# A change to a kernel

A Trainium2 kernel in raw Bass. Each change is traced through the code before it is run; then its result is given, and at the end why.

## The inputs

From the reference program:

~~~python
kernel_name = 'mk_gnn_preln_d4_gnn_r16_25f08c'
~~~

The reference program's inputs, by name, type and shape:

~~~text
x: float32 [6250, 256]
src: int32 [100000]
dst: int32 [100000]
edge_attr_128: float32 [100000, 128]
edge_type_16: int32 [100000]
edge_weight: float32 [100000]
node_vec1: float32 [6250, 1]
node_vec1_n2: float32 [6250, 1]
L0_gnn_weight: float32 [256, 256]
L0_gnn_b: float32 [256]
L1_gnn_z_in: float32 [512, 256]
L1_gnn_z_out: float32 [512, 256]
L1_gnn_W_cent: float32 [1, 256]
L1_gnn_b_cent: float32 [256]
L1_gnn_W_vor: float32 [1, 256]
L1_gnn_b_vor: float32 [256]
L1_gnn_W_sum: float32 [128, 256]
L1_gnn_b_sum: float32 [256]
L2_gnn_wq: float32 [256, 256]
L2_gnn_bq: float32 [256]
L2_gnn_wk: float32 [256, 256]
L2_gnn_bk: float32 [256]
L2_gnn_wv: float32 [256, 256]
L2_gnn_bv: float32 [256]
L2_gnn_ws: float32 [256, 256]
L2_gnn_bs: float32 [256]
L2_gnn_we: float32 [1, 1]
L2_gnn_be: float32 [1]
L2_gnn_g1: float32 [256]
L2_gnn_b1: float32 [256]
L2_gnn_g2: float32 [256]
L2_gnn_b2: float32 [256]
L2_gnn_w_ff1: float32 [256, 512]
L2_gnn_b_ff1: float32 [512]
L2_gnn_w_ff2: float32 [512, 256]
L2_gnn_b_ff2: float32 [256]
L3_gnn_relvectors: float32 [16, 256]
L3_gnn_w_ih: float32 [768, 256]
L3_gnn_w_hh: float32 [768, 256]
L3_gnn_b_ih: float32 [768]
L3_gnn_b_hh: float32 [768]
~~~

## The kernel

This version passes the check below. Parts that the changes do not touch are left out, as marked.

~~~python
from contextlib import ExitStack
import concourse.bass as bass
from concourse import mybir
F32 = mybir.dt.float32
BF16 = mybir.dt.bfloat16
I32 = mybir.dt.int32
U16 = mybir.dt.uint16
ALU = mybir.AluOpType
ACT = mybir.ActivationFunctionType
AX = mybir.AxisListType
SP_E, PE_E, DVE_E = mybir.EngineType.SP, mybir.EngineType.PE, mybir.EngineType.DVE
P = 128
NODES, D = 6250, 256
EDGES, ED = 100000, 128
BLOCKS = -(-NODES // P)
# ... lines 16 to 20 left out
TILES = -(-(-(-EDGES // P) + BLOCKS) // (2 * UNROLL)) * 2 * UNROLL
# ... lines 22 to 28 left out
NW = D + ED + 1
DW = D + 16
# ... lines 31 to 34 left out
DEG_MAX = 511
EPS = 1e-5
DC = D // P
class Counter:
    def __init__(self, eng, sem, n=0):
        self.eng, self.sem, self.n = eng, sem, n
    def mark(self, ins):
        ins.then_inc(self.sem, 1)
        self.n = self.n + 1
        return ins
    def wait(self):
        self.eng.wait_ge(self.sem, self.n)
    def link(self, ins):
        self.mark(ins)
        self.wait()
def own_wait(eng, sem, value):
    eng.wait_ge(sem, value)
    eng.nop(nofuse=True)
# ... lines 53 to 70 left out
def row_stats(nc, d, stats, t):
    s = stats
    d.mark(nc.vector.tensor_tensor(t["msum"][:], s[:, :, 1], s[:, :, 4], ALU.add))
    d.mark(nc.vector.tensor_tensor(t["mdif"][:], s[:, :, 1], s[:, :, 4], ALU.subtract))
    d.link(nc.vector.tensor_tensor(t["m2"][:], s[:, :, 2], s[:, :, 5], ALU.add))
    d.link(nc.vector.scalar_tensor_tensor(out=t["mdif"][:], in0=t["mdif"][:], scalar=0.25, in1=t["mdif"][:],
                                          op0=ALU.mult, op1=ALU.mult))
    d.link(nc.vector.scalar_tensor_tensor(out=t["m2"][:], in0=t["m2"][:], scalar=1.0 / D, in1=t["mdif"][:],
                                          op0=ALU.mult, op1=ALU.add))
    return nc.vector.tensor_scalar(t["vare"][:], t["m2"][:], EPS, None, ALU.add)
def build(nc, A, OUT):
    with ExitStack() as whole:
        def sem(name):
            return nc.alloc_semaphore(name=name)
        def sb(ctx, name, shape, dt=F32):
            return ctx.enter_context(nc.sbuf_tensor(name, shape, dt))
        def ps(ctx, name, shape, dt=F32):
            bank = ctx.enter_context(nc.psum_tensor(name, [P, BANK // mybir.dt.size(dt)], dt))
            n = 1
            for s in shape[1:]:
                n *= s
            if len(shape) == 2:
                return bank[0:shape[0], 0:n]
            return bank[0:shape[0], 0:n].rearrange("p (a b) -> p a b", a=shape[1])
        def dram(name, shape, dt=F32):
            return nc.dram_tensor(name, shape, dt, kind="Internal").ap()
# ... lines 97 to 104 left out
        c["ident"] = sb(whole, "ident", [P, P])
# ... lines 106 to 119 left out
            env["nodes"] = sb(mid, "nodes", [P, BLOCKS, NW])
# ... lines 121 to 127 left out
def prepare(env):
    nc, A, c, sb, ps, sem = (env[k] for k in ("nc", "A", "c", "sb", "ps", "sem"))
    by_dst, table_rows, src_records = env["by_dst"], env["table_rows"], env["src_records"]
    HALF = 8
# ... lines 132 to 136 left out
    with nc.cleanup_on_exit(), ExitStack() as ctx:
        X = sb(ctx, "X", [P, BLOCKS, D])
        H = sb(ctx, "H0", [P, BLOCKS, D])
# ... lines 140 to 167 left out
        first = sb(ctx, "first", [P, BLOCKS])
# ... lines 169 to 180 left out
        stats = sb(ctx, "stats", [P, BLOCKS, 6])
        rs = {n: sb(ctx, n, [P, BLOCKS]) for n in ("msum", "mdif", "m2", "vare")}
        vare = rs["vare"]
        half = sb(ctx, "half", [P, BLOCKS])
        rstd = sb(ctx, "rstd", [P, BLOCKS])
        nmr = sb(ctx, "nmr", [P, BLOCKS])
# ... lines 187 to 204 left out
        dve, stats_ready, rstd_ready = sem("prep_dve"), sem("stats_ready"), sem("rstd_ready")
# ... lines 206 to 225 left out
        with nc.Block() as block:
# ... lines 227 to 391 left out
                        last = nc.tensor.transpose(p_win[:, n, :], windows_f[:, n, :], c["ident"][:])
                    last.then_inc(win_turned, 1)
            @block.vector
            def _(ve):
# ... lines 396 to 403 left out
                d.mark(nc.vector.tensor_scalar(c["ident"][:], c["iota"][:], c["pidx"][:, 0:1], None, ALU.is_equal))
# ... lines 405 to 479 left out
                n0 = d.n
# ... lines 481 to 487 left out
                nc.vector.scalar_tensor_tensor(out=nmr[:], in0=rs["msum"][:], scalar=-0.5, in1=rstd[:],
                                               op0=ALU.mult, op1=ALU.mult).then_inc(rstd_ready, 1)
# ... lines 490 to 534 left out
def source_sums(env):
    nc, c, sb, ps, sem = (env[k] for k in ("nc", "c", "sb", "ps", "sem"))
    acc = env["nodes"]
    R = UNROLL
    LAG = 2
    with nc.cleanup_on_exit(), ExitStack() as ctx:
# ... lines 541 to 546 left out
        blk = sb(ctx, "s_blk", [1, TILES], I32)
# ... lines 548 to 555 left out
        summed, added = sem("s_summed"), sem("s_added")
        with nc.Block() as block:
# ... lines 558 to 575 left out
            def _(ac):
                ac.wait_ge(cleared, 2)
                with ac.Fori(0, TURNS) as g:
                    for k in range(R):
                        ac.wait_ge(rec_in[k], g * 16 + 16)
                        nc.scalar.activation(idx[:, k:k + 1], rec[:, k, DST:DST + 1], ACT.Copy).then_inc(idx_ready, 1)
                        nc.scalar.activation(loc[:, k:k + 1], rec[:, k, SRC:SRC + 1], ACT.Identity,
                                             bias=nbase[:, bass.ds(g * R + k, 1)]).then_inc(loc_ready, 1)
# ... lines 584 to 592 left out
            def _(pe):
                def turn(g, opening):
                    for k in range(R):
                        pe.wait_ge(hot_ready, g * (2 * R) + 2 * k + 2)
                        pe.wait_ge(row_in[k], g * 16 + 16)
                        if not opening or k >= 4:
                            pe.wait_ge(added, g * R + (k - 4 + 1))
# ... lines 600 to 606 left out
            def _(ve):
                nc.vector.memset(acc[:], 0.0).then_inc(cleared, 1)
                ve.wait_ge(tables, 48)
                nc.vector.tensor_scalar(nbase[:], blk_all[:], -float(P), None, ALU.mult).then_inc(cleared, 1)
                ve.wait_ge(cleared, 2)
                def hots(g, k):
# ... lines 613 to 615 left out
                    nc.vector.tensor_scalar(hotw[:, k, :], c["iota"][:], loc[:, k:k + 1], rec[:, k, WGT:WGT + 1],
                                            ALU.is_equal, ALU.mult).then_inc(hot_ready, 1)
                def add(t, k, b):
                    ve.wait_ge(summed, t + 1)
                    ve.wait_ge(added, t)
                    s = acc[:, bass.ds(b, 1), :]
                    nc.vector.tensor_tensor(s, s, sums[k % 4][:, 0:NW].rearrange("p (a b) -> p a b", a=1),
                                            ALU.add).then_inc(added, 1)
                def turn(g, opening):
                    lo = 0 if opening else g * R - LAG
                    n = R - LAG if opening else R
                    _, blocks = nc.values_load_multi_w_load_instructions(
                        blk[0:1, bass.ds(lo, n)], engines=(DVE_E,), min_val=0, max_val=BLOCKS - 1,
# ... lines 629 to 634 left out
                with ve.Fori(1, TURNS) as g:
                    turn(g, False)
                _, blocks = nc.values_load_multi_w_load_instructions(
                    blk[0:1, TILES - LAG:TILES], engines=(DVE_E,), min_val=0, max_val=BLOCKS - 1,
                            skip_runtime_bounds_check_because=BLOCK_RANGE)
                for k in range(LAG):
                    add(TILES - LAG + k, R - LAG + k, blocks[k])
def rows_view(ap, i, n=1):
    return ap[bass.ds(i * P, n * P), :].rearrange("(i p) d -> p i d", p=P)
def layers_0_and_1(env):
    nc, A, c, sb, ps, sem = (env[k] for k in ("nc", "A", "c", "sb", "ps", "sem"))
# ... lines 646 to 651 stand in the diff
        wq = sb(ctx, "wq", [P, DC, D])
        wk = sb(ctx, "wk", [P, DC, D])
        wqT = sb(ctx, "wqT", [P, DC, D])
        wkT = sb(ctx, "wkT", [P, DC, D + 1])
        bq = sb(ctx, "bq", [P, DC])
        bqs = sb(ctx, "bqs", [P, DC, P])
        qk = sb(ctx, "qk", [P, DC, D + 1])
        qkb = sb(ctx, "qkb", [P, D + 1])
        b0 = sb(ctx, "b0", [P, D])
        bsum = sb(ctx, "bsum", [P, D])
        gate = sb(ctx, "gate", [2, 2, D])
        nodes = sb(ctx, "node_vecs", [2, 2, TB * P])
        deg_f = sb(ctx, "deg_f", [P, 2, BLOCKS])
        deg = sb(ctx, "deg", [P, 2, BLOCKS], I32)
# ... lines 666 to 698 stand in the diff
        def kchunks(ap):
            return ap.rearrange("(k p) d -> p k d", p=P)
        def blk(i):
            return bass.ds(i, 1)
        def flat(t):
            return t.rearrange("p a d -> p (a d)")
        with nc.Block() as block:
            @block.sync
            def _(sp):
                for t, a in ((wq, kchunks(A["L2_gnn_wq"])), (wk, kchunks(A["L2_gnn_wk"])),
                             (w0, kchunks(A["L0_gnn_weight"]))):
                    sp.dma_start(t[:], a).then_inc(loaded, 16)
                sp.dma_start(wsum[:], A["L1_gnn_W_sum"]).then_inc(loaded, 16)
                sp.dma_start(bq[:], A["L2_gnn_bq"].rearrange("(k p) -> p k", p=P),
                             allow_slow_non_contiguous=True).then_inc(loaded, 16)
                sp.dma_start(wkT[:, :, D], A["L2_gnn_bk"].rearrange("(k p) -> p k", p=P),
                             allow_slow_non_contiguous=True).then_inc(loaded, 16)
                sp.dma_start(b0[:], row("L0_gnn_b").broadcast_to([P, D])).then_inc(loaded, 16)
                sp.dma_start(bsum[:], row("L1_gnn_b_sum").broadcast_to([P, D])).then_inc(loaded, 16)
                for n, (w, b) in enumerate((("L1_gnn_W_cent", "L1_gnn_b_cent"), ("L1_gnn_W_vor", "L1_gnn_b_vor"))):
                    sp.dma_start(gate[0:1, n, :], A[w]).then_inc(loaded, 16)
# ... lines 720 to 777 stand in the diff
                for n, (t, k) in enumerate((t, k) for t in (wq, wk) for k in range(DC)):
                    if n >= 2:
                        pe.wait_ge(prep, n - 1)
                    for j in range(DC):
                        last = nc.tensor.transpose(p_t[n % 2][:, j, :], t[:, k, j * P:(j + 1) * P], c["ident"][:])
                    last.then_inc(prep_t, 1)
                pe.wait_ge(prep, 4)
                pe.wait_ge(bq_ready, 1)
                for k in range(DC):
                    for j in range(DC):
                        last = nc.tensor.matmul(p_o[k][:, 0:D + 1], wqT[:, j, k * P:(k + 1) * P], wkT[:, j, :],
                                                start=j == 0, stop=j == DC - 1)
                    last.then_inc(prep_t, 1)
                for j in range(DC):
                    last = nc.tensor.matmul(p_g[0][:, 0:D + 1], bqs[:, j, :], wkT[:, j, :], start=j == 0, stop=j == DC - 1)
# ... lines 793 to 970 stand in the diff
    R = 2 * UNROLL
    H = UNROLL
    FAR = 2.0 ** 101
    LOWEST = -1e30
    FAR_T, HOT_T, ASK, DOT, MASK, MASK_T, MAX, LOOK, EXP, SUM, ADD = range(1, 12)
    AHEAD = 4
    with nc.cleanup_on_exit(), ExitStack() as ctx:
# ... lines 978 to 994 left out
        p_hot = ps(ctx, "a_p_hot", [P, P])
        p_q = [ps(ctx, f"a_p_q{k}", [P, D + 1]) for k in range(2)]
        p_m = [ps(ctx, f"a_p_m{k}", [P, P]) for k in range(2)]
        p_l = ps(ctx, "a_p_l", [P, 1])
        p_s = [ps(ctx, f"a_p_s{k}", [P, D + 1]) for k in range(2)]
        names = ("loaded", "ones", "begun", "idx_ready", "far_ready", "odd_far_ready", "hot_turned", "hotT_ready", "asked",
                 "dotted", "scored", "masked", "mask_turned", "maxed", "mnew", "dropped", "m_kept", "faded",
                 "looked_up", "m_negated", "part_ready", "summed", "added")
        S = {n: sem("a_" + n) for n in names}
        row_in = [sem(f"a_row_in{k}") for k in range(R)]
        with nc.Block() as block:
            @block.sync
            def _(sp):
                sp.dma_start(web[:, 0:1], A["L2_gnn_we"].broadcast_to([P, 1])).then_inc(S["loaded"], 16)
                sp.dma_start(web[:, 1:2], A["L2_gnn_be"].rearrange("(a b) -> a b", a=1).broadcast_to([P, 1])
                             ).then_inc(S["loaded"], 16)
                sp.wait_ge(S["loaded"], 32)
            @block.gpsimd
            def _(gp):
                nc.gpsimd.memset(row[:], 1.0).then_inc(S["ones"], 1)
                gp.wait_ge(S["ones"], 1)
                def gather(i, k, opening, g):
# ... lines 1017 to 1025 left out
            def _(ac):
# ... lines 1027 to 1033 left out
                def make_far(i, k, opening, g):
                    if k % 2 == 0:
                        return
                    nc.scalar.activation(far[:, k % H, :], c["iota"][:], ACT.Square, bias=c["dloc"][:, bass.ds(i, 1)],
                                         scale=-1.0).then_inc(S["odd_far_ready"], 1)
# ... lines 1039 to 1041 left out
                def mask(i, k, opening, g):
                    ac.wait_ge(S["scored"], i + 1)
                    nc.scalar.activation(masked[:, k % H, :], far[:, k % H, :], ACT.Identity, scale=-FAR,
                                         bias=score[:, k % H:k % H + 1]).then_inc(S["masked"], 1)
                def exponents(i, k, opening, g):
# ... lines 1047 to 1052 left out
                    nc.scalar.activation(part[:, k % H, :], masked[:, k % H, :], ACT.Exp,
                                         bias=mneg[:, k % H:k % H + 1]).then_inc(S["part_ready"], 1)
# ... lines 1055 to 1069 left out
                    nc.tensor.transpose(p_hot, far[:, k % H, :], c["ident"][:]).then_inc(S["hot_turned"], 1)
# ... lines 1071 to 1081 left out
                    nc.tensor.transpose(p_m[k % 2], masked[:, k % H, :], c["ident"][:]).then_inc(S["mask_turned"], 1)
# ... lines 1083 to 1138 left out
                def add(i, k, opening, g):
                    b = blocks[(k + ADD) % R]
                    ve.wait_ge(S["summed"], i + 1)
                    ve.wait_ge(S["faded"], i + 1)
                    ve.wait_ge(S["added"], i)
                    s = acc[:, bass.ds(b, 1), 0:D + 1].rearrange("p a d -> p (a d)")
                    nc.vector.scalar_tensor_tensor(out=s, in0=s, scalar=fade[:, k % H:k % H + 1], in1=p_s[k % 2],
                                                   op0=ALU.mult, op1=ALU.add).then_inc(S["added"], 1)
# ... lines 1147 to 1149 left out
def relation_sums(env):
    nc, c, sb, ps, sem = (env[k] for k in ("nc", "c", "sb", "ps", "sem"))
    acc = env["sums"]
    R = UNROLL
    LAG = 2
    with nc.cleanup_on_exit(), ExitStack() as ctx:
# ... lines 1156 to 1159 left out
        idx_ready, hot_ready, summed, added, cleared = (sem("r_" + n) for n in ("idx_ready", "hot_ready", "summed", "added", "cleared"))
# ... lines 1161 to 1209 left out
                def add(i, k, opening, g):
                    b = blocks[LAG + (k + LAG) % R - LAG]
                    ve.wait_ge(summed, i + 1)
                    ve.wait_ge(added, i)
                    s = acc[:, bass.ds(b, 1), :].rearrange("p a d -> p (a d)")
                    nc.vector.tensor_tensor(s, s, p_s[k % 4], ALU.add).then_inc(added, 1)
                in_turns(ve, TILES, R, (LAG, add), (0, hots), begin=load_blocks)
def layer_2(env):
    nc, A, c, sb, ps, sem = (env[k] for k in ("nc", "A", "c", "sb", "ps", "sem"))
    sums = env["sums"]
    val = env["nodes"]
    TB = TURN_BLOCKS
# ... lines 1222 to 1225 left out
    PEELED = -(-(H3 + TB) // TB)
    AHEAD = 3
# ... lines 1228 to 1235 left out
        xin = sb(ctx, "e_xin", [P, TB, D])
        staged = sb(ctx, "e_staged", [P, 2, D])
        turned = sb(ctx, "e_turned", [P, 2, 2 * DC, P])
# ... lines 1239 to 1245 left out
        half = sb(ctx, "e_half", [P, 1])
        inv, coef = (sb(ctx, "e_" + n, [P, BLOCKS]) for n in ("inv", "coef"))
        st, mv, rstd, nmr = (sb(ctx, "e_" + n, [P, 3, TB, w]) for n, w in (("st", 6), ("mv", 2), ("rstd", 1), ("nmr", 1)))
        p_t = ps(ctx, "e_p_t", [P, 2 * DC, P])
        p_ty = ps(ctx, "e_p_ty", [P, DC, P])
        p_o = [ps(ctx, f"e_p_o{k}", [P, D]) for k in range(2)]
# ... lines 1252 to 1256 left out
        S = {n: sem("e_" + n) for n in names}
        stated, averaged, with_eps, rooted, scaled = ([sem(f"e_{n}{m}") for m in range(3)]
                                                      for n in ("stated", "averaged", "with_eps", "rooted", "scaled"))
# ... lines 1260 to 1262 left out
        LOADS = 5 + len(vec)
# ... lines 1264 to 1267 left out
        def blk(i):
            return bass.ds(i, 1)
        def flat(t):
            return t.rearrange("p a d -> p (a d)")
# ... lines 1272 to 1304 left out
                def scale(m):
                    def step(i, k, opening, g):
                        own_wait(gp, averaged[m], i + 1)
                        nc.gpsimd.tensor_scalar(mv[:, m, k, 1:2], mv[:, m, k, 1:2], EPS, None, ALU.add).then_inc(with_eps[m], 1)
                        own_wait(gp, with_eps[m], i + 1)
                        nc.gpsimd.tensor_tensor(rstd[:, m, k, :], mv[:, m, k, 1:2], half[:], ALU.pow).then_inc(rooted[m], 1)
                        own_wait(gp, rooted[m], i + 1)
                        nc.gpsimd.tensor_scalar(nmr[:, m, k, :], mv[:, m, k, 0:1], rstd[:, m, k, :], -1.0,
                                                ALU.mult, ALU.mult).then_inc(scaled[m], 1)
                    return step
# ... lines 1315 to 1325 left out
                        nc.tensor.transpose(p_t[:, j, :], staged[:, k % 2, j * P:(j + 1) * P], c["ident"][:])
                        last = nc.tensor.transpose(p_t[:, DC + j, :], hin[:, k, j * P:(j + 1) * P], c["ident"][:])
# ... lines 1328 to 1342 left out
                        last = nc.tensor.transpose(p_ty[:, j, :], y[:, k % 2, j * P:(j + 1) * P], c["ident"][:])
# ... lines 1344 to 1365 left out
                def stage(i, k, opening, g):
                    if not opening or k >= 2:
                        ac.wait_ge(S["turned"], i - 1)
                    nc.scalar.activation(staged[:, k % 2, :], flat(sums[:, blk(i), 0:D]), ACT.Copy,
                                         scale=inv[:, blk(i)]).then_inc(S["staged"], 1)
# ... lines 1371 to 1376 left out
                    def step(i, k, opening, g):
                        if not opening or k >= 2:
                            ac.wait_ge(S[used], i - 1)
                        own_wait(ac, scaled[m], i + 1)
                        nc.scalar.activation(slots[:, k % 2, :], flat(val[:, blk(i), 0:D]), ACT.Identity,
                                             bias=nmr[:, m, k, :], scale=rstd[:, m, k, :]).then_inc(S[out], 1)
# ... lines 1383 to 1413 left out
                def value(i):
                    return flat(val[:, blk(i), 0:D])
# ... lines 1416 to 1423 left out
                def statistics(m, ready):
                    def step(i, k, opening, g):
                        own_wait(ve, S[ready], i + 1)
                        nc.vector.bn_stats(st[:, m, k, :], value(i)).then_inc(stated[m], 1)
                    return step
                def average(m):
                    def step(i, k, opening, g):
                        own_wait(ve, stated[m], i + 1)
                        nc.vector.bn_aggr(mv[:, m, k, :], st[:, m, k, :]).then_inc(averaged[m], 1)
                    return step
# ... lines 1434 to 1463 left out
    nc, A, c, sb, ps, sem = (env[k] for k in ("nc", "A", "c", "sb", "ps", "sem"))
    sums, x3, out = env["sums"], env["nodes"], env["OUT"]
    TB = TURN_BLOCKS
# ... lines 1467 to 1477 left out
        staged = sb(ctx, "g_staged", [P, 2, DW])
        turned = sb(ctx, "g_turned", [P, 2, 2 * DC, P])
# ... lines 1480 to 1484 left out
        p_t = [ps(ctx, f"g_p_t{k}", [P, 2 * DC, P]) for k in range(2)]
# ... lines 1486 to 1490 left out
        S = {n: sem("g_" + n) for n in names}
        h_in = [sem(f"g_h_in{k}") for k in range(TB)]
        stored = [sem(f"g_stored{k}") for k in range(TB)]
        def blk(i):
            return bass.ds(i, 1)
        def flat(t):
            return t.rearrange("p a d -> p (a d)")
# ... lines 1498 to 1534 left out
                                last = nc.tensor.transpose(p_t[n % 2][:, j * 2 + q, :], wraw[w][:, r + q, j * P:(j + 1) * P], c["ident"][:])
# ... lines 1536 to 1539 left out
                    last = nc.tensor.transpose(p_t[0][:, j, 0:RELS], rel[:, j * P:(j + 1) * P], c["ident"][0:RELS, 0:RELS])
# ... lines 1541 to 1554 left out
                        nc.tensor.transpose(p_t[k % 2][:, j, :], staged[:, k % 2, j * P:(j + 1) * P], c["ident"][:])
                        nc.tensor.transpose(p_t[k % 2][:, DC + j, :], hin[:, k, j * P:(j + 1) * P], c["ident"][:])
                    if not opening or k >= 1:
                        pe.wait_ge(S["copied"], i * 2)
                    nc.tensor.transpose(p_y, staged[:, k % 2, D:DW], c["ident"][:]).then_inc(S["turned"], 1)
# ... lines 1560 to 1593 left out
                def stage(i, k, opening, g):
                    if not opening or k >= 2:
                        ac.wait_ge(S["turned"], i - 1)
                    nc.scalar.activation(staged[:, k % 2, :], flat(sums[:, blk(i), :]), ACT.Copy).then_inc(S["staged"], 1)
                def copy_turned(i, k, opening, g):
                    ac.wait_ge(S["turned"], i + 1)
                    if not opening or k >= 2:
                        ac.wait_ge(S["n_in"], i - 1)
                    nc.scalar.activation(turned[:, k % 2, :, :], p_t[k % 2], ACT.Copy).then_inc(S["copied"], 1)
                    nc.scalar.activation(typT[0:RELS, k % 2, :], p_y, ACT.Copy).then_inc(S["copied"], 1)
# ... lines 1604 to 1615 left out
                nc.vector.tensor_tensor(b_ih[:, 0:2 * D], b_ih[:, 0:2 * D], b_hh[:, 0:2 * D], ALU.add).then_inc(S["bias"], 1)
# ... lines 1617 to 1634 left out
                    nc.vector.tensor_tensor(v, r, v, ALU.add).then_inc(S["done"], 1)
# ... lines 1636 to 1642 left out
    arrays, A = {}, {}
    for name, value in inputs.items():
        a = np.ascontiguousarray(value)
        arrays["in_" + name] = a
        A[name] = nc.dram_tensor("in_" + name, a.shape, mybir.dt.from_np(a.dtype), kind="ExternalInput").ap()
# ... lines 1648 to 1651 left out
~~~

## The check

Each version is built for the chip and then run in the instruction-level simulator with its race detector on. The run must end, and the outputs must be finite and agree with the reference within bounds. A version can fail by a data race, a semaphore race, a deadlock, NaN or inf, wrong values, a read of memory that it has not written, or a refusal by the build. The simulator fills memory that was never written with NaN and refuses most reads of bytes that still belong to an earlier tile. The race detector takes semaphore waits and drains, with what follows from them, as order. Queue order serves between TensorE's matmuls and transposes, except in the row-tile case below; on another engine it does not order a compute instruction's write after an earlier compute instruction's read, whatever the distance. It also counts as data races, when nothing orders them, two engines on one PSUM bank and 32-partition quadrant, reads included; two matmuls from different row tiles of one tiling mode into one bank and quadrant; and two Pool instructions in which different Q7 cores both read or both write the same 16 partitions, the cores being counted from each operand's start partition. A wait on an engine's compute instruction covers its earlier compute instructions. Most reads of SBUF or PSUM bytes last written under another tensor's name are refused, padding included.

## Change 1, to the kernel above

~~~diff
--- before.py
+++ after.py
@@ -646,6 +646,10 @@
     acc = env["nodes"]
     TB = TURN_BLOCKS
     SCALE = float(D) ** -0.5
+    STAGE, TURN, COPY, TIMES_W, X1, SCALE1, NORM1, X2, SCALE2, H2, TURN_H, COPY_H, TIMES_QK, Q = range(14)
+    GATE_ARGS, GATES, ADD_Z, ADD_GATES = X1, SCALE1, SCALE1, NORM1
+    PEELED = -(-(Q + TB) // TB)
+    AHEAD = 4
     with nc.cleanup_on_exit(), ExitStack() as ctx:
         w0 = sb(ctx, "w0", [P, DC, D])
         wsum = sb(ctx, "wsum", [P, D])
@@ -666,33 +670,32 @@
         deg_slot = sb(ctx, "deg_slot", [P, 2, TB], I32)
         xin = sb(ctx, "xin", [P, TB, D])
         z = sb(ctx, "z", [P, TB, 2, D])
-        turned = sb(ctx, "turned", [P, 2, DC, P])
-        staged = sb(ctx, "staged", [P, 2, D])
+        turned = sb(ctx, "turned", [P, 2, DC + 1, P])
+        staged = sb(ctx, "staged", [P, 2, D + ED])
         sig = sb(ctx, "sig", [P, 2, 2 * D])
+        added = sb(ctx, "added_terms", [P, TB, D])
         h1 = sb(ctx, "h1", [P, 2, D])
         h2 = sb(ctx, "h2", [P, TB, D])
-        stats = sb(ctx, "n_stats", [P, BLOCKS, 6])
-        rs = {n: sb(ctx, "n_" + n, [P, BLOCKS]) for n in ("msum", "mdif", "m2", "vare")}
-        half, rstd, nmr = (sb(ctx, n, [P, BLOCKS]) for n in ("n_half", "n_rstd", "n_nmr"))
-        p_t = [ps(ctx, f"p_t{k}", [P, DC, P]) for k in range(2)]
-        p_o = [ps(ctx, f"p_o{k}", [P, 512]) for k in range(2)]
-        p_g = [ps(ctx, f"p_g{k}", [P, 512]) for k in range(2)]
+        turned_h = sb(ctx, "turned_h", [P, 2, DC, P])
+        half = sb(ctx, "n_half", [P, 1])
+        st, mv, rstd, nmr = (sb(ctx, "n_" + n, [P, 2, TB, w]) for n, w in (("st", 6), ("mv", 2), ("rstd", 1), ("nmr", 1)))
+        p_t = [ps(ctx, f"p_t{k}", [P, DC + 1, P]) for k in range(2)]
+        p_o = [ps(ctx, f"p_o{k}", [P, 2 * D]) for k in range(2)]
+        p_g = [ps(ctx, f"p_g{k}", [P, 2 * D]) for k in range(2)]
+        p_th = ps(ctx, "p_th", [P, DC, P])
+        p_q = ps(ctx, "p_q", [P, D + 1])
         bq_ready = sem("bq_ready")
         loaded, prep, prep_t = sem("n_loaded"), sem("n_prep"), sem("n_prep_t")
         x_in = [sem(f"n_x_in{k}") for k in range(TB)]
-        x_used = sem("n_x_used")
-        sums_staged, attr_staged = sem("sums_staged"), sem("attr_staged")
-        sums_turned, sums_copied, sums_w, x1_ready = sem("sums_turned"), sem("sums_copied"), sem("sums_w"), sem("x1_ready")
-        stats_ready, rstd_ready = sem("n_stats_ready"), sem("n_rstd_ready")
-        vec_ones, vec_in = sem("vec_ones"), sem("vec_in")
+        names = ("staged", "turned", "copied", "times_w", "x_biased", "x1_ready", "edge_terms", "z_added1", "z_added",
+                 "gate_added1", "terms_ready", "h1_ready", "h1_added", "x2_ready", "h2_ready", "h2_turned", "h2_copied",
+                 "h2_qk", "q_ready", "gates_in", "gates_ready", "vec_ones", "vec_in", "z_slot", "deg_ready", "deg_min", "half")
+        S = {n: sem("n_" + n) for n in names}
+        stated, averaged, with_eps, rooted, scaled = ([sem(f"n_{n}{m}") for m in range(2)]
+                                                      for n in ("stated", "averaged", "with_eps", "rooted", "scaled"))
         z_in = [sem(f"z_in{k}") for k in range(TB)]
-        z_slot, deg_ready = sem("z_slot"), sem("deg_ready")
-        h1_ready, gates_in, gates_ready = sem("h1_ready"), sem("gates_in"), sem("gates_ready")
-        attr_turned, attr_copied, attr_w = sem("attr_turned"), sem("attr_copied"), sem("attr_w")
-        x2_ready, x2_stored, h2_ready = sem("x2_ready"), [sem(f"x2_stored{k}") for k in range(TB)], sem("h2_ready")
+        x2_stored = [sem(f"x2_stored{k}") for k in range(TB)]
         h2_stored = [sem(f"h2_stored{k}") for k in range(TB)]
-        h2_turned, h2_copied, h2_qk, q_ready = sem("h2_turned"), sem("h2_copied"), sem("h2_qk"), sem("q_ready")
-        dv = sem("n_dve")
         LOADS = 12
         def row(name):
             return A[name].rearrange("(a d) -> a d", a=1)
@@ -720,58 +723,65 @@
                     sp.dma_start(gate[1:2, n, :], row(b)).then_inc(loaded, 16)
                 def load_x(i, k, opening, g):
                     if not opening:
-                        own_wait(sp, x_used, i - TB + 1)
+                        own_wait(sp, S["x1_ready"], i - TB + 1)
                     if isinstance(i, int) and i == BLOCKS - 1:
                         sp.dma_start(xin[0:LAST_ROWS, k, :], A["x"][i * P:NODES, :]).then_inc(x_in[k], 16)
                     else:
                         sp.dma_start(xin[:, k:k + 1, :], rows_view(A["x"], i)).then_inc(x_in[k], 16)
-                in_turns(sp, BLOCKS, TB, (0, load_x))
-                def vectors(g, first, n):
+                def load_vectors(i, k, opening, g):
+                    if k:
+                        return
+                    if opening:
+                        sp.wait_ge(S["vec_ones"], 1)
+                    else:
+                        own_wait(sp, S["gates_in"], g * TB)
+                    n = NODES - i * P if isinstance(i, int) and i + TB > BLOCKS else TB * P
                     for m, name in enumerate(("node_vec1_n2", "node_vec1")):
-                        sp.dma_start(nodes[0:1, m, 0:n], A[name][bass.ds(first, n), :].rearrange("t o -> o t")
-                                     ).then_inc(vec_in, 16)
-                sp.wait_ge(vec_ones, 1)
-                vectors(0, 0, TB * P)
-                with sp.Fori(1, BLOCKS // TB) as g:
-                    own_wait(sp, gates_in, g * TB)
-                    vectors(g, g * (TB * P), TB * P)
-                last = BLOCKS // TB * TB * P
-                sp.wait_ge(gates_in, BLOCKS // TB * TB)
-                vectors(None, last, NODES - last)
+                        sp.dma_start(nodes[0:1, m, 0:n], A[name][bass.ds(i * P, n), :].rearrange("t o -> o t")
+                                     ).then_inc(S["vec_in"], 16)
                 def store_x2(i, k, opening, g):
                     if not opening:
                         own_wait(sp, x2_stored[k], g * 16)
-                    own_wait(sp, x2_ready, i + 1)
+                    own_wait(sp, S["x2_ready"], i + 1)
                     sp.dma_start(rows_view(env["x_rows"], i), acc[:, blk(i), 0:D]).then_inc(x2_stored[k], 16)
-                in_turns(sp, BLOCKS, TB, (0, store_x2))
                 def store_h2(i, k, opening, g):
-                    own_wait(sp, h2_ready, i + 1)
+                    own_wait(sp, S["h2_ready"], i + 1)
                     sp.dma_start(rows_view(env["h2_rows"], i), h2[:, k:k + 1, :]).then_inc(h2_stored[k], 16)
-                in_turns(sp, BLOCKS, TB, (0, store_h2))
+                in_turns(sp, BLOCKS, TB, (GATE_ARGS + 1, load_vectors), (0, load_x), (AHEAD + X2, store_x2),
+                         (AHEAD + H2, store_h2), peeled=PEELED)
                 for k in range(TB):
                     sp.wait_ge(x2_stored[k], 16 * ROUNDS[k])
                     sp.wait_ge(h2_stored[k], 16 * ROUNDS[k])
             @block.gpsimd
             def _(gp):
-                nc.gpsimd.memset(nodes[:], 1.0).then_inc(vec_ones, 1)
-                nc.gpsimd.memset(half[:], -0.5).then_inc(rstd_ready, 1)
-                gp.wait_ge(deg_ready, 1)
+                nc.gpsimd.memset(nodes[:], 1.0).then_inc(S["vec_ones"], 1)
+                nc.gpsimd.memset(half[:], -0.5).then_inc(S["half"], 1)
+                gp.wait_ge(loaded, 16 * LOADS)
+                gp.wait_ge(S["half"], 1)
+                gp.wait_ge(S["deg_ready"], 1)
                 def gather(i, k, opening, g):
                     if not opening:
-                        own_wait(gp, x2_ready, i - TB + 1)
-                    nc.gpsimd.tensor_copy(deg_slot[:, :, k:k + 1], deg[:, :, blk(i)]).then_inc(z_slot, 1)
-                    own_wait(gp, z_slot, i + 1)
+                        own_wait(gp, S["z_added"], i - TB + 1)
+                    nc.gpsimd.tensor_copy(deg_slot[:, :, k:k + 1], deg[:, :, blk(i)]).then_inc(S["z_slot"], 1)
+                    own_wait(gp, S["z_slot"], i + 1)
                     for n, name in enumerate(("L1_gnn_z_in", "L1_gnn_z_out")):
                         gp.indirect_dma_start(out=z[:, k, n, :], out_offset=None, in_=A[name],
                                               in_offset=bass.IndirectOffsetOnAxis(ap=deg_slot[:, n, k:k + 1], axis=0)
                                               ).then_inc(z_in[k], 16)
-                def rsqrt(n):
-                    gp.wait_ge(stats_ready, n)
-                    gp.wait_ge(rstd_ready, 2 * n - 1)
-                    nc.gpsimd.tensor_tensor(rstd[:], rs["vare"][:], half[:], ALU.pow).then_inc(rstd_ready, 1)
-                rsqrt(1)
-                in_turns(gp, BLOCKS, TB, (0, gather))
-                rsqrt(2)
+                def bias_x(i, k, opening, g):
+                    own_wait(gp, x_in[k], g * 16 + 16)
+                    nc.gpsimd.tensor_tensor(xin[:, k, :], xin[:, k, :], b0[:], ALU.add).then_inc(S["x_biased"], 1)
+                def scale(m):
+                    def step(i, k, opening, g):
+                        own_wait(gp, averaged[m], i + 1)
+                        nc.gpsimd.tensor_scalar(mv[:, m, k, 1:2], mv[:, m, k, 1:2], EPS, None, ALU.add).then_inc(with_eps[m], 1)
+                        own_wait(gp, with_eps[m], i + 1)
+                        nc.gpsimd.tensor_tensor(rstd[:, m, k, :], mv[:, m, k, 1:2], half[:], ALU.pow).then_inc(rooted[m], 1)
+                        own_wait(gp, rooted[m], i + 1)
+                        nc.gpsimd.tensor_scalar(nmr[:, m, k, :], mv[:, m, k, 0:1], rstd[:, m, k, :], -1.0,
+                                                ALU.mult, ALU.mult).then_inc(scaled[m], 1)
+                    return step
+                in_turns(gp, BLOCKS, TB, (SCALE2, scale(1)), (SCALE1, scale(0)), (TIMES_W, bias_x), (0, gather), peeled=PEELED)
             @block.tensor
             def _(pe):
                 pe.wait_ge(loaded, 16 * LOADS)
@@ -793,178 +803,149 @@
                 last.then_inc(prep_t, 1)
                 pe.wait_ge(prep, 7)
                 def turn_sums(i, k, opening, g):
-                    pe.wait_ge(sums_staged, i + 1)
-                    if not opening or k >= 2:
-                        pe.wait_ge(sums_copied, i - 1)
+                    pe.wait_ge(S["staged"], i + 1)
+                    if not opening or k >= 2:
+                        pe.wait_ge(S["copied"], i - 1)
+                    for j in range(DC + 1):
+                        last = nc.tensor.transpose(p_t[k % 2][:, j, :], staged[:, k % 2, j * P:(j + 1) * P], c["ident"][:])
+                    last.then_inc(S["turned"], 1)
+                def times_w(i, k, opening, g):
+                    pe.wait_ge(S["copied"], i + 1)
+                    if not opening or k >= 2:
+                        pe.wait_ge(S["edge_terms"], i - 1)
                     for j in range(DC):
-                        last = nc.tensor.transpose(p_t[k % 2][:, j, :], staged[:, k % 2, j * P:(j + 1) * P], c["ident"][:])
-                    last.then_inc(sums_turned, 1)
-                def sums_times_w(i, k, opening, g):
-                    pe.wait_ge(sums_copied, i + 1)
-                    if not opening or k >= 2:
-                        pe.wait_ge(x1_ready, i - 1)
-                    for j in range(DC):
-                        last = nc.tensor.matmul(p_o[k % 2][:, 0:D], turned[:, k % 2, j, :], w0[:, j, :],
-                                                start=j == 0, stop=j == DC - 1)
-                    last.then_inc(sums_w, 1)
-                in_turns(pe, BLOCKS, TB, (1, sums_times_w), (0, turn_sums))
-                def turn_attr(i, k, opening, g):
-                    pe.wait_ge(attr_staged, i + 1)
-                    if not opening or k >= 2:
-                        pe.wait_ge(attr_copied, i - 1)
-                    nc.tensor.transpose(p_t[k % 2][:, 0, :], staged[:, k % 2, 0:ED], c["ident"][:]).then_inc(attr_turned, 1)
+                        nc.tensor.matmul(p_o[k % 2][:, 0:D], turned[:, k % 2, j, :], w0[:, j, :], start=j == 0, stop=j == DC - 1)
+                    nc.tensor.matmul(p_o[k % 2][:, D:2 * D], turned[:, k % 2, DC, :], wsum[:],
+                                     start=True, stop=True).then_inc(S["times_w"], 1)
                 def gate_arguments(i, k, opening, g):
                     if k == 0:
-                        pe.wait_ge(vec_in, g * 32 + 32)
-                    if not opening or k >= 2:
-                        pe.wait_ge(gates_ready, i - 1)
+                        pe.wait_ge(S["vec_in"], g * 32 + 32)
+                    if not opening or k >= 2:
+                        pe.wait_ge(S["gates_ready"], i - 1)
                     for n in range(2):
                         last = nc.tensor.matmul(p_g[k % 2][:, n * D:(n + 1) * D], nodes[:, n, k * P:(k + 1) * P],
                                                 gate[:, n, :], start=True, stop=True)
-                    last.then_inc(gates_in, 1)
-                def attr_times_w(i, k, opening, g):
-                    pe.wait_ge(attr_copied, i + 1)
-                    if not opening or k >= 2:
-                        pe.wait_ge(x2_ready, i - 1)
-                    nc.tensor.matmul(p_o[k % 2][:, 0:D], turned[:, k % 2, 0, :], wsum[:],
-                                     start=True, stop=True).then_inc(attr_w, 1)
-                in_turns(pe, BLOCKS, TB, (1, attr_times_w), (0, turn_attr), (0, gate_arguments))
+                    last.then_inc(S["gates_in"], 1)
                 def turn_h2(i, k, opening, g):
-                    pe.wait_ge(h2_ready, i + 1)
-                    if not opening or k >= 2:
-                        pe.wait_ge(h2_copied, i - 1)
+                    pe.wait_ge(S["h2_ready"], i + 1)
+                    if not opening or k >= 1:
+                        pe.wait_ge(S["h2_copied"], i)
                     for j in range(DC):
-                        last = nc.tensor.transpose(p_t[k % 2][:, j, :], h2[:, k, j * P:(j + 1) * P], c["ident"][:])
-                    last.then_inc(h2_turned, 1)
+                        last = nc.tensor.transpose(p_th[:, j, :], h2[:, k, j * P:(j + 1) * P], c["ident"][:])
+                    last.then_inc(S["h2_turned"], 1)
                 def h2_times_qk(i, k, opening, g):
-                    pe.wait_ge(h2_copied, i + 1)
-                    if not opening or k >= 2:
-                        pe.wait_ge(q_ready, i - 1)
+                    pe.wait_ge(S["h2_copied"], i + 1)
+                    if not opening or k >= 1:
+                        pe.wait_ge(S["q_ready"], i)
                     for j in range(DC):
-                        last = nc.tensor.matmul(p_o[k % 2][:, 0:D + 1], turned[:, k % 2, j, :], qk[:, j, :],
+                        last = nc.tensor.matmul(p_q, turned_h[:, k % 2, j, :], qk[:, j, :],
                                                 start=j == 0, stop=j == DC - 1)
-                    last.then_inc(h2_qk, 1)
-                in_turns(pe, BLOCKS, TB, (1, h2_times_qk), (0, turn_h2))
+                    last.then_inc(S["h2_qk"], 1)
+                in_turns(pe, BLOCKS, TB, (TIMES_W, times_w), (GATE_ARGS, gate_arguments), (TURN, turn_sums),
+                         (TIMES_QK, h2_times_qk), (TURN_H, turn_h2), peeled=PEELED)
             @block.scalar
             def _(ac):
                 for n in range(2 * DC):
                     ac.wait_ge(prep_t, n + 1)
                     t, k = (wqT, wkT)[n // DC], n % DC
-                    nc.scalar.activation(t[:, :, k * P:(k + 1) * P], p_t[n % 2][:], ACT.Copy).then_inc(prep, 1)
+                    nc.scalar.activation(t[:, :, k * P:(k + 1) * P], p_t[n % 2][:, 0:DC, :], ACT.Copy).then_inc(prep, 1)
                 ac.wait_ge(prep_t, 2 * DC + 3)
                 for k in range(DC):
                     nc.scalar.activation(qk[:, k, :], p_o[k][:, 0:D + 1], ACT.Copy, scale=SCALE).then_inc(prep, 1)
                 nc.scalar.activation(qkb[:], p_g[0][:, 0:D + 1], ACT.Copy, scale=SCALE).then_inc(prep, 1)
-                def stage_sums(i, k, opening, g):
-                    if not opening or k >= 2:
-                        ac.wait_ge(sums_turned, i - 1)
-                    nc.scalar.activation(staged[:, k % 2, :], flat(acc[:, blk(i), 0:D]), ACT.Copy).then_inc(sums_staged, 1)
-                def copy_sums(i, k, opening, g):
-                    ac.wait_ge(sums_turned, i + 1)
-                    if not opening or k >= 2:
-                        ac.wait_ge(sums_w, i - 1)
-                    nc.scalar.activation(turned[:, k % 2, :, :], p_t[k % 2][:], ACT.Copy).then_inc(sums_copied, 1)
-                in_turns(ac, BLOCKS, TB, (1, copy_sums), (0, stage_sums))
-                ac.wait_ge(rstd_ready, 3)
+                def stage(i, k, opening, g):
+                    if not opening or k >= 2:
+                        ac.wait_ge(S["turned"], i - 1)
+                    nc.scalar.activation(staged[:, k % 2, :], flat(acc[:, blk(i), 0:D + ED]), ACT.Copy).then_inc(S["staged"], 1)
+                def copy_turned(i, k, opening, g):
+                    ac.wait_ge(S["turned"], i + 1)
+                    if not opening or k >= 2:
+                        ac.wait_ge(S["times_w"], i - 1)
+                    nc.scalar.activation(turned[:, k % 2, :, :], p_t[k % 2], ACT.Copy).then_inc(S["copied"], 1)
+                def gates(i, k, opening, g):
+                    ac.wait_ge(S["gates_in"], i + 1)
+                    if not opening or k >= 2:
+                        ac.wait_ge(S["terms_ready"], i - 1)
+                    nc.scalar.activation(sig[:, k % 2, :], p_g[k % 2], ACT.Sigmoid).then_inc(S["gates_ready"], 1)
                 def norm_x1(i, k, opening, g):
                     if not opening or k >= 2:
-                        ac.wait_ge(x2_ready, i - 1)
-                    nc.scalar.activation(h1[:, k % 2, :], flat(acc[:, blk(i), 0:D]), ACT.Relu, bias=nmr[:, blk(i)],
-                                         scale=rstd[:, blk(i)]).then_inc(h1_ready, 1)
-                def gates(i, k, opening, g):
-                    ac.wait_ge(gates_in, i + 1)
-                    nc.scalar.activation(sig[:, k % 2, :], p_g[k % 2][:], ACT.Sigmoid).then_inc(gates_ready, 1)
-                def stage_attr(i, k, opening, g):
-                    if opening and k < 2:
-                        ac.wait_ge(sums_turned, BLOCKS)
-                    else:
-                        ac.wait_ge(attr_turned, i - 1)
-                    nc.scalar.activation(staged[:, k % 2, 0:ED], flat(acc[:, blk(i), D:D + ED]), ACT.Copy).then_inc(attr_staged, 1)
-                def copy_attr(i, k, opening, g):
-                    ac.wait_ge(attr_turned, i + 1)
-                    if not opening or k >= 2:
-                        ac.wait_ge(attr_w, i - 1)
-                    nc.scalar.activation(turned[:, k % 2, 0, :], p_t[k % 2][:, 0, :], ACT.Copy).then_inc(attr_copied, 1)
-                in_turns(ac, BLOCKS, TB, (1, copy_attr), (0, stage_attr), (0, norm_x1), (0, gates))
-                ac.wait_ge(rstd_ready, 5)
+                        ac.wait_ge(S["h1_added"], i - 1)
+                    own_wait(ac, scaled[0], i + 1)
+                    nc.scalar.activation(h1[:, k % 2, :], flat(acc[:, blk(i), 0:D]), ACT.Relu, bias=nmr[:, 0, k, :],
+                                         scale=rstd[:, 0, k, :]).then_inc(S["h1_ready"], 1)
                 def norm_x2(i, k, opening, g):
                     if not opening:
-                        ac.wait_ge(h2_turned, i - TB + 1)
+                        ac.wait_ge(S["h2_turned"], i - TB + 1)
                         ac.wait_ge(h2_stored[k], g * 16)
-                    nc.scalar.activation(h2[:, k, :], flat(acc[:, blk(i), 0:D]), ACT.Relu, bias=nmr[:, blk(i)],
-                                         scale=rstd[:, blk(i)]).then_inc(h2_ready, 1)
+                    own_wait(ac, scaled[1], i + 1)
+                    nc.scalar.activation(h2[:, k, :], flat(acc[:, blk(i), 0:D]), ACT.Relu, bias=nmr[:, 1, k, :],
+                                         scale=rstd[:, 1, k, :]).then_inc(S["h2_ready"], 1)
                 def copy_h2(i, k, opening, g):
-                    ac.wait_ge(h2_turned, i + 1)
-                    if not opening or k >= 2:
-                        ac.wait_ge(h2_qk, i - 1)
-                    nc.scalar.activation(turned[:, k % 2, :, :], p_t[k % 2][:], ACT.Copy).then_inc(h2_copied, 1)
-                in_turns(ac, BLOCKS, TB, (1, copy_h2), (0, norm_x2))
+                    ac.wait_ge(S["h2_turned"], i + 1)
+                    if not opening or k >= 2:
+                        ac.wait_ge(S["h2_qk"], i - 1)
+                    nc.scalar.activation(turned_h[:, k % 2, :, :], p_th, ACT.Copy).then_inc(S["h2_copied"], 1)
+                in_turns(ac, BLOCKS, TB, (COPY_H, copy_h2), (COPY, copy_turned), (GATES, gates), (NORM1, norm_x1),
+                         (H2, norm_x2), (STAGE, stage), peeled=PEELED)
             @block.vector
             def _(ve):
-                d = Counter(ve, dv)
                 ve.wait_ge(loaded, 16 * LOADS)
                 for j in range(DC):
                     last = nc.vector.tensor_scalar(bqs[:, j, :], c["ones"][:], bq[:, j:j + 1], None, ALU.mult)
                 last.then_inc(bq_ready, 1)
                 for n, t in enumerate((c["indeg"][:], acc[:, :, NW - 1])):
-                    d.mark(nc.vector.tensor_scalar(deg_f[:, n, :], t, float(DEG_MAX), None, ALU.min))
-                d.wait()
-                nc.vector.tensor_copy(deg[:], deg_f[:]).then_inc(deg_ready, 1)
-                n0 = d.n
-                def add_bias(i, k, opening, g):
-                    ve.wait_ge(x_in[k], g * 16 + 16)
-                    nc.vector.tensor_tensor(xin[:, k, :], xin[:, k, :], b0[:], ALU.add).then_inc(dv, 1)
+                    nc.vector.tensor_scalar(deg_f[:, n, :], t, float(DEG_MAX), None, ALU.min).then_inc(S["deg_min"], 1)
+                ve.wait_ge(S["deg_min"], 2)
+                nc.vector.tensor_copy(deg[:], deg_f[:]).then_inc(S["deg_ready"], 1)
+                def value(i):
+                    return flat(acc[:, blk(i), 0:D])
                 def make_x1(i, k, opening, g):
-                    ve.wait_ge(dv, i + (n0 + 1))
-                    ve.wait_ge(sums_w, i + 1)
-                    nc.vector.tensor_tensor(flat(acc[:, blk(i), 0:D]), p_o[k % 2][:, 0:D], xin[:, k, :], ALU.add).then_inc(x1_ready, 1)
-                def x1_stats(i, k, opening, g):
-                    ve.wait_ge(x1_ready, i + 1)
-                    nc.vector.bn_stats(flat(stats[:, blk(i), :]), flat(acc[:, blk(i), 0:D])).then_inc(x_used, 1)
-                in_turns(ve, BLOCKS, TB, (2, x1_stats), (1, make_x1), (0, add_bias))
-                d.n = n0 + BLOCKS
-                ve.wait_ge(x_used, BLOCKS)
-                row_stats(nc, d, stats, rs).then_inc(stats_ready, 1)
-                ve.wait_ge(rstd_ready, 2)
-                nc.vector.scalar_tensor_tensor(out=nmr[:], in0=rs["msum"][:], scalar=-0.5, in1=rstd[:],
-                                               op0=ALU.mult, op1=ALU.mult).then_inc(rstd_ready, 1)
-                n1 = d.n
-                STEPS2 = 6
+                    ve.wait_ge(S["x_biased"], i + 1)
+                    ve.wait_ge(S["times_w"], i + 1)
+                    nc.vector.tensor_tensor(value(i), p_o[k % 2][:, 0:D], xin[:, k, :], ALU.add).then_inc(S["x1_ready"], 1)
+                def edge_terms(i, k, opening, g):
+                    nc.vector.scalar_tensor_tensor(out=added[:, k, :], in0=bsum[:], scalar=flat(acc[:, blk(i), NW - 1:NW]),
+                                                   in1=p_o[k % 2][:, D:2 * D], op0=ALU.mult, op1=ALU.add
+                                                   ).then_inc(S["edge_terms"], 1)
+                def add_z(n, before, after):
+                    def step(i, k, opening, g):
+                        ve.wait_ge(S[before], i + 1)
+                        ve.wait_ge(z_in[k], g * 32 + 32)
+                        nc.vector.tensor_tensor(added[:, k, :], added[:, k, :], z[:, k, n, :], ALU.add).then_inc(S[after], 1)
+                    return step
+                def add_gate(n, before, after):
+                    def step(i, k, opening, g):
+                        ve.wait_ge(S[before], i + 1)
+                        ve.wait_ge(S["gates_ready"], i + 1)
+                        nc.vector.tensor_tensor(added[:, k, :], added[:, k, :], sig[:, k % 2, n * D:(n + 1) * D],
+                                                ALU.add).then_inc(S[after], 1)
+                    return step
+                def add_h1(i, k, opening, g):
+                    ve.wait_ge(S["h1_ready"], i + 1)
+                    nc.vector.tensor_tensor(value(i), value(i), h1[:, k % 2, :], ALU.add).then_inc(S["h1_added"], 1)
                 def make_x2(i, k, opening, g):
-                    a = flat(acc[:, blk(i), 0:D])
-                    done = i * STEPS2 + n1
-                    def add(n, t):
-                        nc.vector.tensor_tensor(a, a, t, ALU.add).then_inc(dv, 1)
-                        ve.wait_ge(dv, done + n)
-                    ve.wait_ge(h1_ready, i + 1)
-                    add(1, h1[:, k % 2, :])
-                    nc.vector.scalar_tensor_tensor(out=a, in0=bsum[:], scalar=flat(acc[:, blk(i), NW - 1:NW]), in1=a,
-                                                   op0=ALU.mult, op1=ALU.add).then_inc(dv, 1)
-                    ve.wait_ge(dv, done + 2)
-                    ve.wait_ge(z_in[k], g * 32 + 32)
-                    add(3, z[:, k, 0, :])
-                    add(4, z[:, k, 1, :])
-                    ve.wait_ge(gates_ready, i + 1)
-                    add(5, sig[:, k % 2, 0:D])
-                    add(6, sig[:, k % 2, D:2 * D])
-                    ve.wait_ge(attr_w, i + 1)
-                    nc.vector.tensor_tensor(a, a, p_o[k % 2][:, 0:D], ALU.add).then_inc(x2_ready, 1)
-                def x2_stats(i, k, opening, g):
-                    ve.wait_ge(x2_ready, i + 1)
-                    nc.vector.bn_stats(flat(stats[:, blk(i), :]), flat(acc[:, blk(i), 0:D]))
-                in_turns(ve, BLOCKS, TB, (1, x2_stats), (0, make_x2))
-                d.n = n1 + BLOCKS * STEPS2
-                d.link(nc.vector.tensor_copy(rs["m2"][:], rs["m2"][:]))
-                row_stats(nc, d, stats, rs).then_inc(stats_ready, 1)
-                ve.wait_ge(rstd_ready, 4)
-                nc.vector.scalar_tensor_tensor(out=nmr[:], in0=rs["msum"][:], scalar=-0.5, in1=rstd[:],
-                                               op0=ALU.mult, op1=ALU.mult).then_inc(rstd_ready, 1)
+                    ve.wait_ge(S["h1_added"], i + 1)
+                    ve.wait_ge(S["terms_ready"], i + 1)
+                    nc.vector.tensor_tensor(value(i), value(i), added[:, k, :], ALU.add).then_inc(S["x2_ready"], 1)
+                def statistics(m, ready):
+                    def step(i, k, opening, g):
+                        own_wait(ve, S[ready], i + 1)
+                        nc.vector.bn_stats(st[:, m, k, :], value(i)).then_inc(stated[m], 1)
+                    return step
+                def average(m):
+                    def step(i, k, opening, g):
+                        own_wait(ve, stated[m], i + 1)
+                        nc.vector.bn_aggr(mv[:, m, k, :], st[:, m, k, :]).then_inc(averaged[m], 1)
+                    return step
                 def make_q(i, k, opening, g):
-                    ve.wait_ge(h2_qk, i + 1)
+                    ve.wait_ge(S["h2_qk"], i + 1)
                     ve.wait_ge(x2_stored[k], g * 16 + 16)
-                    nc.vector.tensor_tensor(flat(acc[:, blk(i), 0:D + 1]), p_o[k % 2][:, 0:D + 1], qkb[:],
-                                            ALU.add).then_inc(q_ready, 1)
-                in_turns(ve, BLOCKS, TB, (0, make_q))
+                    nc.vector.tensor_tensor(flat(acc[:, blk(i), 0:D + 1]), p_q, qkb[:], ALU.add).then_inc(S["q_ready"], 1)
+                in_turns(ve, BLOCKS, TB, (Q, make_q), (X1, make_x1), (ADD_Z, add_z(0, "edge_terms", "z_added1")),
+                         (X2, add_h1), (ADD_GATES, add_gate(0, "z_added", "gate_added1")), (X1, edge_terms),
+                         (X2, make_x2), (X1, statistics(0, "x1_ready")), (ADD_Z, add_z(1, "z_added1", "z_added")),
+                         (ADD_GATES, add_gate(1, "gate_added1", "terms_ready")), (X1, average(0)),
+                         (X2, statistics(1, "x2_ready")), (X2, average(1)), peeled=PEELED)
 def attention(env):
     nc, A, c, sb, ps, sem = (env[k] for k in ("nc", "A", "c", "sb", "ps", "sem"))
     query, acc = env["nodes"], env["sums"]
~~~

### Trace

1. Hunks in order.
 - Constants: STAGE=0, TURN=1, COPY=2, TIMES_W=3, X1=4, SCALE1=5, NORM1=6, X2=7, SCALE2=8, H2=9, TURN_H=10, COPY_H=11, TIMES_QK=12, Q=13. GATE_ARGS=4, GATES=ADD_Z=5, ADD_GATES=6, AHEAD=4.
 - Buffers: `turned`, `staged` widen; `added`, `turned_h`, per-slot `st, mv, rstd, nmr` appear; whole-array `stats` and `rs` go. PSUM gains `p_th`, `p_q`. Most semaphores move into `S`.
 - SP: one pipeline of vectors, x loads and stores. Pool: gather, bias, scale. PE: five steps. ACT: six. DVE: thirteen.

2. PSUM space. `p_t`, `p_o`, `p_g` take two banks each, `p_th` and `p_q` one each, so 8 of 8. Widths are 3·128=384, 512, 512, 256 and 257 fp32, each within the 512 of a bank. It fits exactly.

3. Can the two groups in one `p_o` bank disturb each other? The product in columns 0:256 finishes its two matmuls before the start=True matmul on 256:512. The Trainium skill's PSUM page says that first matmul clears bits, not data, over the bank. No later accumulation touches 0:256, so the sums stay.

4. Is `p_o` reused safely? DVE reads it in `make_x1` after `ve.wait_ge(S["times_w"], i + 1)`, then in `edge_terms`, which comes later in the same turn's list and queue. PE returns to the bank after `S["edge_terms"], i - 1`: for i=2 it needs 1, meaning block 0. That wait covers the earlier `make_x1`. The preparation use of `p_o` and `p_g` ends at `pe.wait_ge(prep, 7)`.

5. Single banks. `turn_h2` for i=1 waits `h2_copied` 1; `h2_times_qk` for i=1 waits `q_ready` 1. `p_t` waits `copied` i-1, `p_g` waits `gates_ready` i-1. No two engines meet in a bank.

6. Does `added[:, k, :]` have order on DVE? `edge_terms` increments, `add_z(0)` waits `edge_terms`, `add_z(1)` waits `z_added1`, the gates wait `z_added` and `gate_added1`, and `make_x2` waits `terms_ready`. The overwrite for block i+TB is a write after `make_x2`'s read, which queue order does not cover. Statistics(1) waits `x2_ready` i+1 at turn i+7; `edge_terms(i+TB)` runs at turn i+TB+4, after it for TB of 4 or more. TURN_BLOCKS is in left-out lines.

7. `acc` value of block i. `stage` reads 0:384, then the chain staged, turned, copied, times_w leads to `make_x1`. `bn_stats` reads it; `average` waits `stated`; `add_h1` comes after `h1_ready`, which follows `scaled[0]`. `make_x2` waits `h1_added`; statistics(1) waits `x2_ready`. `make_q` writes 0:257 after `h2_qk` (which follows `norm_x2`) and `x2_stored[k]` at g*16+16. `edge_terms` reads column 384, which nobody overwrites. All ordered.

8. Slots of `st, mv, rstd, nmr`. For m=0, average(0) of block i+TB runs in DVE turn i+TB+4, after `add_h1` of i+TB-3 waited on `h1_ready`; that covers `norm_x1(i)`, and with it Pool's reads. For m=1 DVE does not wait for `h2_ready` directly. Yet `add_h1(i+4)` in turn i+11 waits for `norm_x1(i+4)`, ACT turn i+10, and ACT issued `norm_x2(i)` in turn i+9. A wait covers earlier instructions, so `scaled[1]` of block i and all of its readers are done. `add_h1` precedes statistics(1) in the list. The reuse is ordered for TB of at least 4.

9. Other double buffers. `sig` waits `terms_ready` i-1, after both gate adds. `h1` waits `h1_added`; `staged` waits `turned`; `turned` waits `times_w`; `turned_h` waits `h2_qk`; `h2` waits `h2_turned` and `h2_stored[k]` g*16. `z` and `deg_slot` wait `z_added`, which follows both gathers' 32. `xin` waits `x1_ready`; Pool's in-place bias waits x_in at g*16+16 and b0 through `loaded`. The last load fills 6250-48·128=106 rows; the slot's other rows hold older data where TB is below 49.

10. Vectors. SP waits `gates_in` g*TB before rewriting `nodes`; PE waits `vec_in` g*32+32 at k=0. For block 48, if it opens a round, n=6250-6144=106. Two DMAs share the semaphore, but the full 32 is awaited and no third is in flight.

11. Deadlock. By turn t, PE needs ACT t-1 for copied, staged, h2_ready and h2_copied(t-12), DVE t's first step for q_ready(t-13), and ACT t's first step for h2_copied(t-11). Those first steps need only PE t-1. `times_w` needs edge_terms(t-5), DVE t-1.
 - ACT t needs PE t-1, Pool t-1 for `scaled`, DVE t-1 for terms(t-7) and h1_added(t-8), and SP t-TB+4 for h2_stored(t-9-TB).
 - DVE t needs ACT t-1, PE t-1, Pool t-1 for x_biased(t-4), and SP t-2 for x2_stored(t-13).
 - Pool t needs DVE t-1, SP t-3 and DVE t-TB+5 for the gather.
 - SP t needs DVE t-4 and ACT t-4 for stores, and DVE t-TB+4 for loads.

12. The ahead case: PE turn u at k=0 needs vectors issued at SP turn u+1, since the offset is 5 against 4. SP u+1 puts load_vectors first; SP u needs DVE u-4, ACT u-4 and x1 of u-TB. `gates_in` there needs PE u-1. No ring closes; at TB=4 the make_x1 of DVE u needs PE u-1, Pool u-1 and, through make_q before it, SP u-2.

13. First and last turns. Largest offset is 13 on both SP (4+9) and DVE, and PEELED covers 13+TB turns. The body of `in_turns` is left out; `layer_2` hands in a PEELED constant of the same form. If `k` and `opening` belong to the item, as `blocks[(k + ADD) % R]` suggests, the counts above hold.

14. Operands. Pool's compute touches only SBUF: xin, b0, mv, half, rstd, nmr, deg, deg_slot, nodes. `edge_terms` has one PSUM input and SBUF scalar and bsum. ACT copies of `p_t[:, 0:DC, :]` match `wqT` shapes. Values: bn_aggr's mean and variance, EPS added, power -0.5, nmr=-mean·rstd. The terms of x2 are the same six, summed in another order. `half` is written before `gp.wait_ge(S["half"], 1)`.

15. Names and space. Semaphore `n_half` shares its name with a tensor; `layer_2` already has tensor `e_staged` beside semaphore "e_staged", where S includes staged. SBUF grows by `added` (TB KiB), 1+1+2 KiB and 80·TB bytes for `st, mv, rstd, nmr`, less about 2.5 KiB. The total cannot be formed, since the life of `env["sums"]` is unseen.

16. Weighing: no fault was found in the printed lines. The riskiest new access is the reuse of per-slot `mv`/`st` for m=1; `ve.wait_ge(S["h1_ready"], i + 1)` in `add_h1` closes it through ACT's queue. Remaining doubt lies in space and in the unseen `in_turns`. The forecast is that the version passes.

Verdict before the run: it passes the check (chance of passing: 80 in 100).

### Result

The version passed the check.

## Why change 1 passed

A near version deadlocked:

~~~text
DeadlockException: Deadlock detected!
simulate(): machine quiescent with 5 timeline(s) still parked — deadlock:
  Core 0: SP waits for DVE, DVE waits for PE, PE waits for SP.
  The program has branches, so an instruction said to be still to come may never run.
  Core 0: SP is stuck at I-3795 (EventSemaphore, just before kernel.py:730): n_x1_ready (Sem115) is 13 and must be >= 14. DVE I-7160 (TensorTensor, kernel.py:905) would add 1, but comes 3 instructions after I-7156, where DVE is stuck; 17 more instructions would add to it.
[cut]
~~~

From that version to this one:

~~~diff
--- before.py
+++ after.py
@@ -748,5 +748,5 @@
                     own_wait(sp, S["h2_ready"], i + 1)
                     sp.dma_start(rows_view(env["h2_rows"], i), h2[:, k:k + 1, :]).then_inc(h2_stored[k], 16)
-                in_turns(sp, BLOCKS, TB, (0, load_x), (AHEAD + GATE_ARGS - 1, load_vectors), (AHEAD + X2, store_x2),
+                in_turns(sp, BLOCKS, TB, (GATE_ARGS + 1, load_vectors), (0, load_x), (AHEAD + X2, store_x2),
                          (AHEAD + H2, store_h2), peeled=PEELED)
                 for k in range(TB):
~~~

The change could most easily have broken where SP feeds PE: `gate_arguments` waits `S["vec_in"]`, and SP must reach `load_vectors` without needing anything that comes after that wait. The line that keeps this is `in_turns(sp, BLOCKS, TB, (GATE_ARGS + 1, load_vectors), (0, load_x), ...`.

In the near version the vectors of block b stood at turn b+7, behind `load_x`. The message fits TB = 6 (TURN_BLOCKS is not printed): "must be >= 14" is `i - TB + 1` at i = 19, the turn that would load the vectors of block 12. PE likely stood at turn 16 in `gate_arguments` for block 12, so `h2_times_qk` for block 4, later in that turn, never ran. DVE turn 17 begins with `make_q` for block 4 and could not reach `make_x1` for block 13, which leaves `n_x1_ready` at 13. The ring is SP, DVE, PE, as printed.

Now those vectors issue first in turn 17. By then SP has needed at most `x1_ready` 11, from `load_x` in turn 16, and `x2_ready` 6 and `h2_ready` 4, from that turn's stores. `gates_in` 12 comes from PE turn 15. The rule is from the code: each queue runs its list in order, so a wait there holds every later step.

On a chip. No chip run of this version is shown, and a pass in the simulator leaves that open.

The trace in hindsight. Step 12 decided it: "PE turn u at k=0 needs vectors issued at SP turn u+1". With TB = 6 its claims recount: stores in SP turn u need DVE and ACT turn u-4, `load_x` needs DVE turn u-2, and `gates_in` in SP turn u+1 needs PE turn u-1. Two side remarks of the trace are false, and neither touches the verdict. Step 11 says that the first steps of ACT and DVE "need only PE t-1", but `make_q` also waits `x2_stored[k]`, from SP turn t-2, as the same step lists further down. Step 14 counts six terms of x2: six go into `added`, and `x1` and `h1` make eight, the same eight as before the change. The final step named the `mv`/`st` slots as riskiest; step 8 closes that reuse for TB of at least 4, while the near run failed at the place step 12 examined. Steps 6, 8 and 12 rested on the unprinted TURN_BLOCKS, step 13 on the left-out `in_turns`, and step 15 on an unformed space total. The pass settles those doubts for the build and the simulator.

To carry over. When phases are merged into one turn-staggered pipeline, find for each consumer the producer's turn and place in its own queue's list. Then check that every wait standing before it, buffer-reuse waits included, can be met while the consumer is blocked.
